# A change to a kernel

A Trainium2 kernel in raw Bass. Each change is traced through the code before it is run; then its result is given, and at the end why.

## The inputs

From the reference program:

~~~python
kernel_name = 'mk_perceiver_d2_seqx_r4_3cf217'
~~~

The reference program's inputs, by name, type and shape:

~~~text
x: float32 [128, 32, 256]
ctx_1024: float32 [128, 257, 256]
mask_BxSxS2_ik1: int32 [128, 32, 257]
L0_xattn_Wq: float32 [256, 256]
L0_xattn_bq: float32 [256]
L0_xattn_Wk: float32 [256, 256]
L0_xattn_bk: float32 [256]
L0_xattn_Wv: float32 [256, 256]
L0_xattn_bv: float32 [256]
L0_xattn_Wo: float32 [256, 256]
L0_xattn_bo: float32 [256]
L0_attn_W_in: float32 [512, 256]
L0_attn_conv_w: float32 [256, 3]
L0_attn_W_x: float32 [96, 256]
L0_attn_W_dt: float32 [256, 64]
L0_attn_b_dt: float32 [256]
L0_attn_A_log: float32 [256, 16]
L0_attn_D_param: float32 [256]
L0_attn_W_C: float32 [256, 16]
L0_attn_W_out: float32 [256, 256]
L0_ffn_w1: float32 [1024, 256]
L0_ffn_b1: float32 [1024]
L0_ffn_w2: float32 [256, 1024]
L0_ffn_b2: float32 [256]
L1_xattn_Wq: float32 [256, 256]
L1_xattn_Wk: float32 [256, 256]
L1_xattn_Wv: float32 [256, 256]
L1_xattn_Wo: float32 [256, 256]
L1_attn_w_qkv: float32 [256, 768]
L1_attn_w_proj: float32 [256, 256]
L1_attn_b_proj: float32 [256]
L1_ffn_switch_w: float32 [256, 8]
L1_ffn_switch_b: float32 [8]
L1_ffn_w1: float32 [8, 256, 1024]
L1_ffn_b1: float32 [8, 1024]
L1_ffn_w2: float32 [8, 1024, 256]
L1_ffn_b2: float32 [8, 256]
~~~

## The kernel

This version passes the check below. Parts that the changes do not touch are left out, as marked.

~~~python
from contextlib import ExitStack
import numpy as np
import concourse.bass as bass
from concourse import mybir
F32 = mybir.dt.float32
F16 = mybir.dt.float16
F8 = mybir.dt.float8e4
BF16 = mybir.dt.bfloat16
I32 = mybir.dt.int32
U32 = mybir.dt.uint32
ALU = mybir.AluOpType
ACT = mybir.ActivationFunctionType
AX = mybir.AxisListType
P = 128
D = 256
NB, T, S2 = 128, 32, 257
TOK = NB * T
NT = TOK // P
H, DH = 16, 16
GB = P // T
C = D // P
EPS = 1e-5
WS = 64.0
PS = 4096.0
BIG = 3.0e38
def wait(eng, sem, value):
    if isinstance(value, int) and value <= 0:
        return
    eng.wait_ge(sem, value)
# ... lines 30 to 32 left out
class Space:
    def __init__(self, nc, ctx, name):
        self.nc, self.ctx, self.name, self.numbers = nc, ctx, name, []
        ctx.callback(self.clear)
    def clear(self):
        if not self.numbers:
            return
        with self.nc.Block() as block:
            @block.sync
            def _(sync):
                first = None
                for n in sorted(self.numbers) + [None]:
                    if first is None:
                        first = last = n
                    elif n is not None and n == last + 1:
                        last = n
                    else:
                        sync.sem_clear(range(first, last + 1))
                        first = last = n
    def sb(self, name, shape, dt):
        return self.ctx.enter_context(self.nc.sbuf_tensor(f"{self.name}_{name}", shape, dt))
    def ps(self, name, shape, dt=F32):
        return self.ctx.enter_context(self.nc.psum_tensor(f"{self.name}_{name}", shape, dt))
    def sem(self, name):
# ... lines 57 to 130 stand in the diff
        ctxp = [(sb(f"ctxh{n}", [P, GB, C, S2], F16), sb(f"ctxl{n}", [P, GB, C, S2], F16)) for n in range(2)]
        mraw = sb("mraw", [P, GB, S2], I32)
        keep = [sb(f"keep{n}", [P, GB, S2], F32) for n in range(2)]
        xn = sb("xn", [P, D], F32)
# ... lines 135 to 163 left out
        SC = 0.25 / (WS * WS)
        PXS = 1.0 if soft else PS
        const_in, bias_ready, px_zeroed = sem("const_in"), sem("bias_ready"), sem("px_zeroed")
        ctx_in = [sem(f"ctx_in{n}") for n in range(2)]
# ... lines 168 to 174 stand in the diff
        k_mm, k_hi, k_lo = sem("k_mm"), sem("k_hi"), sem("k_lo")
        v_mm, v_hi, v_lo = sem("v_mm"), sem("v_hi"), sem("v_lo")
# ... lines 177 to 183 left out
        block = ctx.enter_context(nc.Block())
# ... lines 185 to 203 left out
        def _(sync):
            if soft:
                for t, k in ((bq, "q"), (bk, "k"), (bv, "v")):
                    sync.dma_start(t[:], d[pre + "b" + k]).then_inc(const_in, 16)
                sync.dma_start(bo[:], d[pre + "bo"].rearrange("(a n) -> a n", a=1).to_broadcast([P, D]))\
                    .then_inc(const_in, 16)
            def load(i, gp):
                g = i * 2 + gp
                wait(sync, ctx_split, g - 1)
                sync.dma_start(ctx32[gp][:], d["ctxT"][bass.ds(g, 1)].rearrange("a p j c s -> (a p) j c s"))\
                    .then_inc(ctx_in[gp], 16)
                if soft:
                    wait(sync, mask_used, g)
                    src = d["mask"][bass.ds(g * GB, GB)].rearrange("j q k -> q j k")
                    for h in range(4):
                        sync.dma_start(mraw[32 * h:32 * h + 32], src).then_inc(mask_in, 16)
            def body(i):
                for gp in range(2):
                    load(i, gp)
            run(sync, body)
        @block.gpsimd
        def _(pool):
# ... lines 226 to 230 left out
            def split(i, gp):
                g = i * 2 + gp
                hi, lo = ctxp[gp]
# ... lines 234 to 259 left out
            def norm(i, c):
# ... lines 261 to 279 left out
            def body(i):
                for c in range(8):
                    gp, j = c // 4, c % 4
                    if started(i, c, 1):
                        norm(i, c)
# ... lines 285 to 289 left out
            norm(LASTI, 8)
        @block.tensor
# ... lines 292 to 298 stand in the diff
            def queries(i, gp):
                g = i * 2 + gp
                pe.wait_ge(xn_lo, g + 1)
                for h in range(C):
                    last = mm_split(pe, psA[:, h * P:(h + 1) * P],
                                    [both(W["q"], lambda w: w[:, c, h * P:(h + 1) * P]) for c in range(C)],
                                    [both(xnp, lambda x: x[:, c, :]) for c in range(C)], True, True)
                last.then_inc(q_mm, 1)
            def row257(i, gp):
# ... lines 308 to 314 left out
                mm_split(pe, psA[0:96, :], [both(xk, lambda x: x[:, c, :]) for c in range(C)],
                         [both(W["v"], lambda w: w[:, c, :]) for c in range(C)], True, True).then_inc(vx_mm, 1)
# ... lines 317 to 325 left out
            def transpose257(i, c):
# ... lines 327 to 333 left out
                pe.transpose(psX, px[jp][:], con["ident"][:]).then_inc(pxT_mm, 1)
# ... lines 335 to 366 left out
            def pv257(i, c):
# ... lines 368 to 371 left out
                for j in ((c - 3) % GB, (c - 2) % GB):
                    for half in range(C):
                        at = ((j % 2) * C + half) * P
# ... lines 375 to 472 left out
        def _(act):
# ... lines 474 to 516 left out
            def probs(i, c):
                b, n, j = i * 8 + (c - 1), (c - 1) % 2, (c - 1) % GB
                if soft:
                    act.wait_ge(nm_ready, b + 1)
                    for h in range(4):
                        last = act.activation(prob[n][:, h, :], prob[n][:, h, :], ACT.Exp, bias=nm[n][:, h:h + 1],
                                              scale=SC, accum_out=sm[n][:, h:h + 1])
                    last.then_inc(exp_done, 1)
                else:
# ... lines 526 to 529 left out
                    act.activation(dst, psSx[:, 4 * j:4 * j + 4].unsqueeze(1).to_broadcast([P, 3, 4]), ACT.Sigmoid,
                                   scale=SC)
# ... lines 532 to 573 left out
        def _(dve):
            if soft:
                dve.wait_ge(const_in, 64)
                for t in (bq, bk, bv):
                    dve.tensor_scalar(t[:], t[:], WS, None, ALU.mult).then_inc(bias_ready, 1)
            else:
                for t in (bq, bk, bv):
                    dve.memset(t[:], 0.0).then_inc(bias_ready, 1)
            dve.wait_ge(bias_ready, 3)
# ... lines 583 to 589 stand in the diff
                dve.tensor_tensor(xnp[1][:].rearrange("p c t -> p (c t)"), psA,
                                  xnp[0][:].rearrange("p c t -> p (c t)"), ALU.subtract).then_inc(xn_lo, 1)
            def lo_q(i, gp):
                g = i * 2 + gp
                dve.wait_ge(q_hi, g + 1)
                for h in range(C):
                    last = dve.scalar_tensor_tensor(qp[1][:, h, :], psA[:, h * P:(h + 1) * P], bq[:, h:h + 1],
                                                    qp[0][:, h, :], ALU.add, ALU.subtract)
                last.then_inc(q_lo, 1)
            def lo_257(i, gp):
# ... lines 600 to 604 left out
                dve.tensor_tensor(vx3[32:64, :], psA[32:64, :], vx3[32:64, :], ALU.subtract).then_inc(vx_lo, 1)
                dve.wait_ge(vx_lo, g + 1)
                wait(dve, o_full, (g - 1) * 2)
                dve.tensor_tensor(vxm[gp][:], vx3[:].unsqueeze(1).to_broadcast([96, GB, D]),
                                  con["vmask"][:], ALU.mult).then_inc(vxm_ready, 1)
# ... lines 610 to 613 left out
            def softmax_max(i, c):
# ... lines 615 to 623 left out
                dve.scalar_tensor_tensor(prob[n][:, :, 256],
                                         keep[gp][:, j, 256:257].to_broadcast([P, 4]), NEG,
                                         psSx[:, 4 * j:4 * j + 4], ALU.add, ALU.min).then_inc(s_min, 1)
# ... lines 627 to 668 left out
            def extract(i, c):
# ... lines 670 to 673 left out
                src = psO[:].rearrange("p (n h t) -> p n h t", h=4, t=T)
# ... lines 675 to 748 left out
            extract(LASTI, 9)
# ... lines 750 to 763 stand in the diff
        xn = sb("xn", [P, D], F32)
# ... lines 765 to 767 left out
        psX = ps("psX", [P, 512])
# ... lines 769 to 775 stand in the diff
        block = ctx.enter_context(nc.Block())
        LASTI = NI - 1
        def run(eng, body):
            body(0)
            with eng.Fori(1, LASTI) as i:
# ... lines 781 to 787 left out
        def _(sync):
            sync.dma_start(w2[:], d["L0_ffn_w2"].rearrange("(k p) o -> p k o", p=P)).then_inc(const_in, 16)
            sync.dma_start(b1[:], d["L0_ffn_b1"]).then_inc(const_in, 16)
            sync.dma_start(b2[:], d["L0_ffn_b2"].rearrange("(a n) -> a n", a=1).to_broadcast([P, D])).then_inc(const_in, 16)
        @block.tensor
# ... lines 793 to 799 stand in the diff
                last.then_inc(xnT_mm, 1)
            def hidden(i, c, k):
                gp = c // SPAN
                pe.wait_ge(xn_lo, i * 8 + (gp + 1) * SPAN)
                done = i * 16 + (gp * HC + k)
                wait(pe, h_done, done - 3)
                prods = [p for cc in range(C) for p in split_products(
                    (W1[0][:, cc, k * P:(k + 1) * P], W1[1][:, cc, k * P:(k + 1) * P]),
# ... lines 808 to 835 left out
        def _(act):
            act.wait_ge(const_in, 48)
            def hi_xn(i, c):
                n, gp, t = i * 8 + c, (c // SPAN) % 2, c % SPAN
                act.wait_ge(xnT_mm, n + 1)
                wait(act, h_mm, (i * 2 + c // SPAN - 1) * HC)
                act.activation(xnp[gp][0][:, :, t * P:(t + 1) * P], psX[:, 0:D].rearrange("p (c t) -> p c t", c=C),
                               ACT.Copy).then_inc(xn_hi, 1)
            def relu(i, c, k):
                gp = c // SPAN
                done = i * 16 + (gp * HC + k)
                wait_apart(act, h_mm, done + 1, act_passed)
# ... lines 848 to 861 left out
        def _(dve):
            dve.wait_ge(const_in, 48)
            dve.tensor_copy(w2q[:], w2[:], saturate=False).then_inc(wq_ready, 1)
            dve.tensor_copy(b2q[:], b2[:]).then_inc(wq_ready, 1)
            def lo_xn(i, c):
                n, gp, t = i * 8 + c, (c // SPAN) % 2, c % SPAN
                dve.wait_ge(xn_hi, n + 1)
                dve.tensor_tensor(xnp[gp][1][:, :, t * P:(t + 1) * P], psX[:, 0:D].rearrange("p (c t) -> p c t", c=C),
                                  xnp[gp][0][:, :, t * P:(t + 1) * P], ALU.subtract).then_inc(xn_lo, 1)
# ... lines 871 to 877 stand in the diff
                wait(dve, x_done, n - 1)
                dve.tensor_tensor(y16[c % 2][:], psY[c % 2][:, 0:D], b2q[:], ALU.add).then_inc(y_done, 1)
                dve.wait_ge(y_done, n + 1)
                row = xres[:, bass.ds(n * D, D)]
                dve.tensor_tensor(row, row, y16[c % 2][:], ALU.add).then_inc(x_done, 1)
# ... lines 883 to 892 left out
                        residual(i, c)
# ... lines 894 to 900 stand in the diff
    YS = 1.0 / 32
    with ExitStack() as ctx:
        sp = Space(nc, ctx, "m0")
        sb, ps, sem = sp.sb, sp.ps, sp.sem
        pre = "L0_attn_"
        Win = (sb("winh", [P, C, 2 * D], F16), sb("winl", [P, C, 2 * D], F16))
# ... lines 907 to 913 stand in the diff
        xn = sb("xn", [P, 2, D], F32)
# ... lines 915 to 931 left out
        b_dram = nc.dram_tensor("m0_b", (2, NS * ST), F32, kind="Internal").ap()
# ... lines 933 to 939 stand in the diff
        bp_out, bbc_in = [sem(f"bp_out{n}") for n in range(2)], [sem(f"bbc_in{n}") for n in range(2)]
# ... lines 941 to 946 left out
        block = ctx.enter_context(nc.Block())
# ... lines 948 to 955 left out
        def flat(t):
            return t[:].rearrange("p c t -> p (c t)")
        @block.sync
        def _(sync):
            for t, k in ((conv_w, "conv_w"), (b_dt, "b_dt"), (d_par, "D_param"), (a_log, "A_log")):
                sync.dma_start(t[:], d[pre + k]).then_inc(const_in, 16)
            def spread_b(i, c):
                n, turn = i * U + c, c % 2
                wait_apart(sync, bp_done, n + 1, sync_passed)
                sync.dma_start(b_dram[turn].rearrange("(n t) -> n t", n=NS), bp[turn][R:R + NS, :])\
                    .then_inc(bp_out[turn], 16)
                wait_apart(sync, bp_out[turn], (i * 2 + c // 2 + 1) * 16, sync_passed)
                wait_apart(sync, bx_done, (n - 1) * 2, sync_passed)
                sync.dma_start(Bbc[turn][:].rearrange("p n t -> p (n t)"),
                               b_dram[turn].rearrange("(a n) -> a n", a=1).to_broadcast([P, NS * ST]))\
                    .then_inc(bbc_in[turn], 16)
            def body(i):
                for c in range(U):
                    spread_b(i, c)
            run(sync, body)
        @block.gpsimd
        def _(pool):
            for h in range(C):
                pool.memset(A[h][:], 0.0).then_inc(zeroed, 1)
            def drive(i, c, h):
                n = i * U + c
                pool.wait_ge(bbc_in[c % 2], (i * 2 + c // 2 + 1) * 16)
                pool.wait_ge(u_done, n + 1)
                wait(pool, s_mm, n * 2 + (h - 1))
                pool.tensor_tensor(S[h][:], Bbc[c % 2][:], u[c % U][:, h, :].unsqueeze(1).to_broadcast([P, NS, ST]),
                                   ALU.mult).then_inc(bx_done, 1)
            drive(0, 0, 0)
            def body(i):
                for c in range(U):
                    drive(i, c, 1)
                    if exists(i, c, 1):
                        drive(i + (c + 1) // U, (c + 1) % U, 0)
            run(pool, body)
        @block.tensor
        def _(pe):
            def products(out, lhs, rhs):
                prods = [p for a, b in zip(lhs, rhs) for p in split_products(a, b)]
                for m, (a, b) in enumerate(prods):
                    last = pe.matmul(out, a, b, start=m == 0, stop=m == len(prods) - 1)
                return last
            def part(pair, f):
# ... lines 1002 to 1008 stand in the diff
                        last = pe.transpose(psX[:, k * ST + t * P:k * ST + (t + 1) * P], xn[:, t, k * P:(k + 1) * P],
                                            con["ident"][:])
                last.then_inc(xnT_mm, 1)
# ... lines 1012 to 1035 left out
            def dt_c(i, c):
# ... lines 1037 to 1040 left out
                for rows, out, done in ((slice(0, R), psDt, dt_mm), (slice(R, 96), psCm, c_mm)):
# ... lines 1042 to 1046 left out
                    last.then_inc(done, 1)
# ... lines 1048 to 1173 left out
        def _(dve):
            dve.wait_ge(rate_exp, 1)
            dve.tensor_scalar(rate[:], rate[:], -1.0, None, ALU.mult).then_inc(rate_ready, 1)
            def ln(i, c):
# ... lines 1178 to 1184 stand in the diff
                dve.tensor_tensor(flat(xnp[1]), psX[:], flat(xnp[0]), ALU.subtract).then_inc(xn_lo, 1)
            def conv(i, c):
# ... lines 1187 to 1190 left out
                src = [psC[:, h * ST:(h + 1) * ST].rearrange("p (b t) -> p b t", t=T) for h in range(C)]
                for h in range(C):
                    dve.tensor_scalar(bt[h], src[h], conv_w[:, h, 1:2], None, ALU.mult).then_inc(cv_step, 1)
                for k, (to, fr) in enumerate(((slice(1, T), slice(0, T - 1)), (slice(0, T - 1), slice(1, T)))):
                    for h in range(C):
                        dve.wait_ge(cv_step, n * 6 + (2 * k + h + 1))
                        dve.scalar_tensor_tensor(bt[h][:, :, to], src[h][:, :, fr], conv_w[:, h, 2 * k:2 * k + 1],
                                                 bt[h][:, :, to], ALU.mult, ALU.add).then_inc(cv_step, 1)
            def lo_xs(i, c):
                n = i * U + c
                dve.wait_ge(xs_hi, n + 1)
                dve.tensor_tensor(xsp[1][:], xs[c % U][:], xsp[0][:], ALU.subtract).then_inc(xs_lo, 1)
# ... lines 1203 to 1207 left out
            def dt_u(i, c):
# ... lines 1209 to 1211 left out
                dve.scalar_tensor_tensor(dt[c % U][:], sp_r[:], 1e-5, sp_a[:], ALU.add, ALU.add).then_inc(dt_done, 1)
# ... lines 1213 to 1222 left out
            def read_out(i, c):
# ... lines 1224 to 1237 left out
                dve.scalar_tensor_tensor(yp[1][:], y[:], YS, yp[0][:], ALU.mult, ALU.subtract).then_inc(y_lo, 1)
            def residual(i, c):
# ... lines 1240 to 1243 left out
                dve.scalar_tensor_tensor(o[:], psO[:], 1.0 / (YS * WS), zs[turn][:], ALU.mult, ALU.mult).then_inc(o_done, 1)
                dve.wait_ge(o_done, n + 1)
                row = xres[:, bass.ds(n * (2 * D), 2 * D)]
                dve.tensor_tensor(row, row, o[:], ALU.add).then_inc(x_done, 1)
# ... lines 1248 to 1270 left out
                    if exists(i, c, 3):
                        ln(i + (c + 3) // U, (c + 3) % U)
# ... lines 1273 to 1279 stand in the diff
    with ExitStack() as ctx:
        sp = Space(nc, ctx, "a1")
# ... lines 1282 to 1288 stand in the diff
        xn = sb("xn", [P, 2, D], F32)
        (xnp,) = parts("xn", [P, C, ST], 1)
# ... lines 1291 to 1296 left out
        o = sb("o", [P, C * GB, T], F32)
        (obp,) = parts("ob", [P, C, P], 1)
# ... lines 1299 to 1305 stand in the diff
        s_mm, s_add, s_max, s_sub, exp_done = (sem(k) for k in ("s_mm", "s_add", "s_max", "s_sub", "exp_done"))
        s_sum, r_ready, p_norm, t_mm, pt_hi, pt_lo = (sem(k) for k in ("s_sum", "r_ready", "p_norm", "t_mm", "pt_hi", "pt_lo"))
        pv_mm, o_part, o_ext, ob_hi, ob_lo = (sem(k) for k in ("pv_mm", "o_part", "o_ext", "ob_hi", "ob_lo"))
        y_mm, x_first, x_done = sem("y_mm"), sem("x_first"), sem("x_done")
        block = ctx.enter_context(nc.Block())
# ... lines 1311 to 1318 left out
        def flat(t):
# ... lines 1320 to 1323 left out
        def _(sync):
            sync.dma_start(b_proj[:], d["L1_attn_b_proj"].rearrange("(a n) -> a n", a=1).to_broadcast([P, D]))\
                .then_inc(const_in, 16)
        @block.gpsimd
        def _(pool):
# ... lines 1329 to 1337 left out
            def sub(i, c):
                g = i * 2 * U + c
                pool.wait_ge(s_max, g + 1)
                pool.tensor_tensor(prob[c % 2][:], prob[c % 2][:], mx[c % 2][:].unsqueeze(2).to_broadcast([P, V4 * GB, T]),
                                   ALU.subtract).then_inc(s_sub, 1)
            def norm(i, c):
# ... lines 1344 to 1369 left out
        def _(pe):
            def products(out, lhs, rhs):
                prods = [p for a, b in zip(lhs, rhs) for p in split_products(a, b)]
                for m, (a, b) in enumerate(prods):
                    last = pe.matmul(out, a, b, start=m == 0, stop=m == len(prods) - 1)
                return last
            def part(pair, f):
# ... lines 1377 to 1383 stand in the diff
                        last = pe.transpose(psXV[:, k * ST + t * P:k * ST + (t + 1) * P], xn[:, t, k * P:(k + 1) * P],
                                            con["ident"][:])
                last.then_inc(xnT_mm, 1)
            def qk(i, c, first, psum, taken, ahead, done):
# ... lines 1388 to 1394 left out
                last.then_inc(done, 1)
# ... lines 1396 to 1429 left out
            def attend(i, c):
# ... lines 1431 to 1435 left out
                for v in range(V4):
                    half = slice(v % 2 * 64, v % 2 * 64 + 64)
                    for j in range(GB):
                        at = v // 2 * 512 + j * P
# ... lines 1440 to 1470 left out
        def _(act):
# ... lines 1472 to 1497 left out
            def hi_pT(i, c):
# ... lines 1499 to 1501 left out
                act.activation(flat(pT[0][:]), psT[:], ACT.Copy, scale=PS).then_inc(pt_hi, 1)
            def hi_ob(i, c):
# ... lines 1504 to 1506 left out
                act.activation(flat(obp[0][:]), flat(o[:]), ACT.Copy, scale=1.0 / PS).then_inc(ob_hi, 1)
# ... lines 1508 to 1525 left out
        def _(dve):
            dve.wait_ge(const_in, 16)
            def ln(i, c):
# ... lines 1529 to 1535 stand in the diff
                dve.tensor_tensor(flat(dst[1][:]), psum[:], flat(dst[0][:]), ALU.subtract).then_inc(done, 1)
            def lo_xn(i, c):
                lo(i, c, xn_hi, xnp, psXV, xn_lo)
            def lo_q(i, c):
                lo(i, c, q_hi, qp[c % 2], psQK, q_lo)
            def lo_k(i, c):
                lo(i, c, k_hi, K[c % 2], psQK, k_lo)
# ... lines 1543 to 1560 left out
            def sum_recip(i, c):
                g = i * 2 * U + c
                dve.wait_ge(exp_done, g + 1)
                dve.tensor_reduce(sm[c % 2][:], prob[c % 2][:], AX.X, ALU.add).then_inc(s_sum, 1)
# ... lines 1565 to 1571 left out
            def extract(i, c):
# ... lines 1573 to 1575 left out
                src = psO[:].rearrange("p (n h t) -> p n h t", h=4, t=T)
# ... lines 1577 to 1587 left out
            def residual(i, c):
# ... lines 1589 to 1591 left out
                dve.scalar_tensor_tensor(row, psY[:, 0:D], 1.0 / (WS * WS), row, ALU.mult, ALU.add).then_inc(x_first, 1)
                dve.wait_ge(x_first, g + 1)
                dve.tensor_tensor(row, row, b_proj[:], ALU.add).then_inc(x_done, 1)
# ... lines 1595 to 1600 left out
            def body(i):
                for c in range(2 * U):
# ... lines 1603 to 1616 left out
                    lo_ob(i, c)
                    if c % 2 and exists(i, c // 2, 3, 1):
# ... lines 1619 to 1625 stand in the diff
    PIECE = C * F
    PROB, ID, MEAN, RSTD, ROW = D, D + 1, D + 2, D + 3, D + 4
    assert FC * D == PIECE and SLOTS == 39
    with ExitStack() as ctx:
        sp = Space(nc, ctx, "e1")
        sb = sp.sb
        W = (sb("wh", [P, 2 * E * PIECE], F16), sb("wl", [P, 2 * E * PIECE], F16))
# ... lines 1633 to 1641 stand in the diff
    with ExitStack() as ctx:
        sp = Space(nc, ctx, "e1r")
        sb, ps, sem = sp.sb, sp.ps, sp.sem
        stage = [sb(f"stage{n}", [P, PIECE], F32) for n in range(2)]
        sw, s_bias = sb("sw", [P, C, E], F32), sb("s_bias", [P, E], F32)
        tri, ones, desc, slot, tokid = (sb(k, [P, n], t) for k, n, t in (
            ("tri", P, F32), ("ones", P, F32), ("desc", E, F32), ("slot", SLOTS, F32), ("tokid", NT + 1, I32)))
        consts = {"tri": tri, "ones": ones, "desc": desc, "slot": slot, "tokid": tokid}
        pad = sb("pad", [P, ROW], F32)
        xn = sb("xn", [P, D], F32)
        xnT = [sb(f"xnT{n}", [P, D], F32) for n in range(2)]
        meta = sb("meta", [P, NT, 4], F32)
        lg, ex, oh = sb("lg", [P, NT, E], F32), sb("ex", [P, NT, E], F32), sb("oh", [P, NT, E], F32)
        m1, m2 = sb("m1", [P, NT], F32), sb("m2", [P, NT], F32)
        tot, inc, go_on = sb("tot", [P, E, NT], F32), sb("inc", [P, E, NT], F32), sb("go_on", [P, E, NT], F32)
        cnt, cnt_i, till, off = sb("cnt", [P, E], F32), sb("cnt_i", [P, E], I32), sb("till", [P, E], F32), sb("off", [P, E], F32)
        cmp, own = sb("cmp", [P, SLOTS, E], F32), sb("own", [P, SLOTS], F32)
        place = sb("place", [P, NT], U32)
        row = [sb(f"row{n}", [P, ROW], F32) for n in range(4)]
        idx = [sb(f"idx{n}", [P, 1], U32) for n in range(4)]
        psX, psL, psR = ps("psX", [P, 512]), ps("psL", [P, 512]), ps("psR", [P, 512])
# ... lines 1663 to 1670 stand in the diff
        block = ctx.enter_context(nc.Block())
        LASTI = NPIECE // 2 - 1
        def run(eng, body):
            body(0)
            with eng.Fori(1, LASTI) as i:
# ... lines 1676 to 1678 left out
        def _(sync):
            sync.dma_start(sw[:], d["L1_ffn_switch_w"].rearrange("(c p) e -> p c e", p=P)).then_inc(const_in, 16)
            sync.dma_start(s_bias[:], d["L1_ffn_switch_b"].rearrange("(a n) -> a n", a=1).to_broadcast([P, E]))\
                .then_inc(const_in, 16)
            sync.dma_start(b1[:], d["L1_ffn_b1"]).then_inc(const_in, 16)
            sync.dma_start(b2[:], d["L1_ffn_b2"].rearrange("(a e) n -> a (e n)", a=1).to_broadcast([P, E * D]))\
                .then_inc(const_in, 16)
            for name, tile in consts.items():
                sync.dma_start(tile[:], d["rt_" + name]).then_inc(const_in, 16)
            def body(i):
                for c in range(2):
                    wait_apart(sync, w_lo, i * 2 + (c - 1), passed)
                    sync.dma_start(stage[c][:], d["L1_ffn_w"][bass.ds(i * 2 + c, 1)].rearrange("a p n -> (a p) n"))\
                        .then_inc(w_in[c], 16)
            run(sync, body)
        @block.tensor
        def _(pe):
# ... lines 1696 to 1702 stand in the diff
                last.then_inc(xnT_mm, 1)
            def logits(i, c):
                t = i * 4 + c
                pe.wait_ge(xnT_done, t + 1)
                for k in range(C):
                    last = pe.matmul(psL[:, bass.ds(t * E, E)], xnT[c % 2][:, k * P:(k + 1) * P], sw[:, k, :],
                                     start=k == 0, stop=k == C - 1)
                last.then_inc(l_mm, 1)
            def body(i):
                for c in range(4):
                    transpose(i, c)
                    logits(i, c)
            run(pe, body)
            pe.wait_ge(oh_ready, 1)
            picked = oh[:].rearrange("p t e -> p (t e)")
            pe.matmul(psR[:, 0:NT * E], tri[:], picked, start=True, stop=True)
            pe.matmul(psR[:, NT * E:], ones[:], picked, start=True, stop=True).then_inc(r_mm, 1)
        @block.scalar
        def _(act):
            def hi_w(i, c):
                act.wait_ge(w_in[c], i * 16 + 16)
                act.activation(W[0][:, bass.ds((i * 2 + c) * PIECE, PIECE)], stage[c][:], ACT.Copy, scale=WS).then_inc(w_hi, 1)
            def take(i, c):
                t = i * 4 + c
                act.wait_ge(xnT_mm, t + 1)
                wait(act, l_mm, t - 1)
                act.activation(xnT[c % 2][:], psX[:, 0:D], ACT.Copy).then_inc(xnT_done, 1)
            def body(i):
                for c in range(2):
                    take(i, 2 * c)
                    take(i, 2 * c + 1)
                    hi_w(i, c)
            run(act, body)
            act.wait_ge(step, 3)
            act.activation(ex[:], lg[:], ACT.Exp).then_inc(e_done, 1)
            def copy_x(i, c):
                wait(act, placed[c], i * 16)
                act.activation(row[c][:, 0:D], xres[:, bass.ds((i * 4 + c) * D, D)], ACT.Copy).then_inc(x_copied, 1)
            def body(i):
                for c in range(4):
                    copy_x(i, c)
            run(act, body)
        @block.vector
        def _(dve):
            dve.wait_ge(const_in, 144)
            dve.memset(pad[:, 0:D + 4], 0.0).then_inc(pad_ready, 1)
            dve.wait_ge(pad_ready, 1)
            dve.tensor_copy(pad[:, ID:ID + 1].bitcast(I32), tokid[:, NT:NT + 1]).then_inc(pad_ready, 1)
            dve.memset(go_on[:], 1.0).then_inc(pad_ready, 1)
# ... lines 1752 to 1765 stand in the diff
                at = bass.ds(n * PIECE, PIECE)
                dve.scalar_tensor_tensor(W[1][:, at], stage[c][:], WS, W[0][:, at], ALU.mult, ALU.subtract).then_inc(w_lo, 1)
# ... lines 1768 to 1774 left out
            def did(ins):
                ins.then_inc(step, 1)
                k[0] += 1
                dve.wait_ge(step, k[0])
            def over_e(t):
                return t[:].unsqueeze(2).to_broadcast([P, NT, E])
            dve.wait_ge(l_mm, NT)
# ... lines 1782 to 1830 left out
        def _(pool):
            pool.wait_ge(pad_ready, 2)
            pool.dma_start(rows_dram.rearrange("(s p) f -> p s f", p=P),
                           pad[:].unsqueeze(1).to_broadcast([P, SLOTS, ROW])).then_inc(pad_out, 16)
            pool.wait_ge(pad_out, 16)
            def put(i, c):
                t = i * 4 + c
                wait_apart(pool, x_copied, t + 1, pool_passed)
                wait_apart(pool, meta_copied, t * 2 + 2, pool_passed)
                pool.indirect_dma_start(rows_dram, bass.IndirectOffsetOnAxis(ap=idx[c][:], axis=0), row[c][:], None)\
                    .then_inc(placed[c], 16)
            def body(i):
                for c in range(4):
                    put(i, c)
            run(pool, body)
            for c in range(4):
                pool.wait_ge(placed[c], 16 * NT // 4)
def expert_tiles(nc, con, W, b1, b2, owner, rows_dram, out):
    SLOTS, PIECE, FC, U = owner.shape[1], 2048, 8, 4
    PROB, ID, MEAN, RSTD, ROW = D, D + 1, D + 2, D + 3, D + 4
    with ExitStack() as ctx:
        sp = Space(nc, ctx, "e1t")
        sb, ps, sem = sp.sb, sp.ps, sp.sem
        row = [sb(f"row{n}", [P, ROW], F32) for n in range(U)]
        xn = [sb(f"xn{n}", [P, D], F32) for n in range(2)]
# ... lines 1856 to 1864 left out
        xn_done, xnT_mm, xn_hi, xn_lo = sem("xn_done"), sem("xnT_mm"), sem("xn_hi"), sem("xn_lo")
        h_mm, g_done, hid_hi, hid_lo = sem("h_mm"), sem("g_done"), sem("hid_hi"), sem("hid_lo")
        y_mm, y_taken, o_done = sem("y_mm"), sem("y_taken"), sem("o_done")
        passed, pool_passed, act_passed, pe_passed, dve_passed = (sem(k) for k in (
            "passed", "pool_passed", "act_passed", "pe_passed", "dve_passed"))
        block = ctx.enter_context(nc.Block())
# ... lines 1871 to 1878 left out
        def at(i, c, off):
# ... lines 1880 to 1883 left out
        def _(sync):
            def load(i, c):
                s = i * U + c
                wait_apart(sync, put[c], i * 16, passed)
                sync.dma_start(row[c][:], rows_dram[bass.ds(s * P, P)]).then_inc(row_in[c], 16)
            def body(i):
                for c in range(U):
                    if exists(i, c, 0):
                        load(i, c)
            run(sync, body)
# ... lines 1894 to 1988 left out
        def _(dve):
# ... lines 1990 to 1995 left out
            def lo_xn(i, c):
                s = i * U + c
                dve.wait_ge(xn_hi, s + 1)
                dve.tensor_tensor(xnp[c % 2][1][:].rearrange("p c t -> p (c t)"), psX[:, 0:D],
                                  xnp[c % 2][0][:].rearrange("p c t -> p (c t)"), ALU.subtract).then_inc(xn_lo, 1)
# ... lines 2001 to 2006 left out
            def finish(i, c):
# ... lines 2008 to 2011 left out
                dve.scalar_tensor_tensor(yb[:], psY[c % 2][:, 0:D], 1.0 / WS, b2[:, bass.ds(e * D, D)],
                                         ALU.mult, ALU.add).then_inc(y_taken, 1)
# ... lines 2014 to 2020 left out
            def body(i):
                for c in range(U):
# ... lines 2023 to 2029 left out
                    if exists(i, c, -1):
                        finish(*at(i, c, -1))
            run(dve, body)
def program(nc, d, out, phases):
    with ExitStack() as ctx:
        sp = Space(nc, ctx, "all")
        xres = sp.sb("xres", [P, NT * D], F32)
# ... lines 2037 to 2042 stand in the diff
            def _(sync):
                sync.dma_start(xres[:].rearrange("p (g f) -> p g f", f=D),
                               d["x"].rearrange("(g p) f -> p g f", p=P)).then_inc(x_in, 16)
                for name, tile in con.items():
                    sync.dma_start(tile[:], d["con_" + name]).then_inc(con_in, 16)
# ... lines 2048 to 2054 stand in the diff
            @block.sync
            def _(sync):
                sync.dma_start(out[0:TOK].rearrange("(g p) f -> p g f", p=P),
# ... lines 2058 to 2069 stand in the diff
    p = np.arange(P)
    mask8 = (p[:, None] // DH == np.arange(8)[None, :]).astype(np.float16)
# ... lines 2072 to 2085 left out
def layouts(inputs):
    a = {k: np.asarray(v) for k, v in inputs.items()}
    ctx = a.pop("ctx_1024")
# ... lines 2089 to 2104 left out
    E = w1.shape[0]
# ... lines 2106 to 2121 left out
~~~

## The check

Each version is built for the chip and then run in the instruction-level simulator with its race detector on. The run must end, and the outputs must be finite and agree with the reference within bounds. A version can fail by a data race, a semaphore race, a deadlock, NaN or inf, wrong values, a read of memory that it has not written, or a refusal by the build. The simulator fills memory that was never written with NaN and refuses most reads of bytes that still belong to an earlier tile.

## Change 1, to the kernel above

~~~diff
--- before.py
+++ after.py
@@ -57,74 +57,79 @@
         sem = self.ctx.enter_context(self.nc.semaphore(f"{self.name}_{name}"))
         self.numbers.append(sem.num)
         return sem
-def load_split_weights(nc, name, pairs):
-    with ExitStack() as ctx:
-        sp = Space(nc, ctx, name)
-        width = max(h.shape[1] * h.shape[2] for _, h, _, _ in pairs)
-        stage = [sp.sb(f"stage{n}", [P, width], F32) for n in range(2)]
-        landed = [sp.sem(f"landed{n}") for n in range(2)]
-        hi_done, lo_done = sp.sem("hi_done"), sp.sem("lo_done")
-        block = ctx.enter_context(nc.Block())
-        def view(n):
-            _, h, _, _ = pairs[n]
-            k, c, o = h.shape
-            return stage[n % 2][0:k, 0:c * o].rearrange("p (c o) -> p c o", c=c)
-        @block.sync
-        def _(sync):
-            for n, (w, h, _, _) in enumerate(pairs):
-                wait(sync, lo_done, n - 1)
-                src = w.rearrange("(c p) o -> p c o", p=h.shape[0])
-                sync.dma_start(view(n), src).then_inc(landed[n % 2], 16)
-        @block.scalar
-        def _(act):
-            for n, (_, h, _, scale) in enumerate(pairs):
-                act.wait_ge(landed[n % 2], 16 * (n // 2 + 1))
-                act.activation(h[:], view(n), ACT.Copy, scale=scale).then_inc(hi_done, 1)
-        @block.vector
-        def _(dve):
-            for n, (_, h, lo, scale) in enumerate(pairs):
-                dve.wait_ge(landed[n % 2], 16 * (n // 2 + 1))
-                dve.wait_ge(hi_done, n + 1)
-                dve.scalar_tensor_tensor(lo[:], view(n), scale, h[:], ALU.mult, ALU.subtract).then_inc(lo_done, 1)
 def wait_apart(eng, sem, value, passed):
     if isinstance(value, int) and value <= 0:
         return
     eng.wait_ge(sem, value)
     if not isinstance(value, int):
         eng.sem_inc(passed, 1)
-class LayerNorm:
-    STEPS = 14
+def begin_layer(nc, name, xres, norm, pairs):
+    with ExitStack() as ctx:
+        sp = Space(nc, ctx, name)
+        stage = [sp.sb(f"stage{n}", list(h.shape), F32) for n, (_, h, _, _) in enumerate(pairs)]
+        landed = [sp.sem(f"landed{n}") for n in range(len(pairs))]
+        hi_done, lo_done = sp.sem("hi_done"), sp.sem("lo_done")
+        statistics = Statistics(sp)
+        block = ctx.enter_context(nc.Block())
+        @block.sync
+        def _(sync):
+            for n, (w, h, _, _) in enumerate(pairs):
+                sync.dma_start(stage[n][:], w.rearrange("(c p) o -> p c o", p=h.shape[0])).then_inc(landed[n], 16)
+        @block.scalar
+        def _(act):
+            for n, (_, h, _, scale) in enumerate(pairs):
+                act.wait_ge(landed[n], 16)
+                act.activation(h[:], stage[n][:], ACT.Copy, scale=scale).then_inc(hi_done, 1)
+        @block.vector
+        def _(dve):
+            statistics(dve, xres, norm)
+            for n, (_, h, lo, scale) in enumerate(pairs):
+                dve.wait_ge(landed[n], 16)
+                dve.wait_ge(hi_done, n + 1)
+                dve.scalar_tensor_tensor(lo[:], stage[n][:], scale, h[:], ALU.mult, ALU.subtract).then_inc(lo_done, 1)
+            dve.wait_ge(lo_done, len(pairs))
+class Statistics:
     def __init__(self, sp):
-        self.stats, self.mv, self.passed = sp.sb("ln_stats", [P, 6], F32), sp.sb("ln_mv", [P, 2], F32), sp.sem("ln_passed")
-        self.v, self.y, self.t, self.u = (sp.sb(f"ln_{k}", [P, 1], F32) for k in "vytu")
-        self.step, self.stats_in = sp.sem("ln_step"), sp.sem("ln_stats_in")
-    def __call__(self, dve, n, xrow, out):
+        self.stats, self.mv = sp.sb("ln_stats", [P, NT * 6], F32), sp.sb("ln_mv", [P, NT, 2], F32)
+        self.v, self.t, self.u = (sp.sb(f"ln_{k}", [P, NT], F32) for k in "vtu")
+        self.counted, self.step = sp.sem("ln_counted"), sp.sem("ln_step")
+    def __call__(self, dve, xres, norm):
         k = [0]
         def did(ins):
             ins.then_inc(self.step, 1)
             k[0] += 1
-            dve.wait_ge(self.step, n * self.STEPS + k[0])
-        v, y, t, u = (z[:] for z in (self.v, self.y, self.t, self.u))
-        dve.bn_stats(self.stats[:], xrow).then_inc(self.stats_in, 1)
-        wait_apart(dve, self.stats_in, n + 1, self.passed)
-        did(dve.bn_aggr(self.mv[:], self.stats[:]))
-        did(dve.tensor_scalar(v, self.mv[:, 1:2], EPS, None, ALU.add))
+            dve.wait_ge(self.step, k[0])
+        with dve.Fori(0, NT - 1) as g:
+            dve.bn_stats(self.stats[:, bass.ds(g * 6, 6)], xres[:, bass.ds(g * D, D)]).then_inc(self.counted, 1)
+        dve.wait_ge(self.counted, NT)
+        for g in range(NT - 1):
+            dve.bn_aggr(self.mv[:, g, :], self.stats[:, g * 6:(g + 1) * 6])
+        did(dve.bn_aggr(self.mv[:, NT - 1, :], self.stats[:, (NT - 1) * 6:]))
+        v, y, t, u = self.v[:], norm["rstd"][:], self.t[:], self.u[:]
+        did(dve.tensor_copy(norm["mean"][:], self.mv[:, :, 0]))
+        did(dve.tensor_scalar(v, self.mv[:, :, 1], EPS, None, ALU.add))
         did(dve.tensor_scalar(t.bitcast(I32), v.bitcast(I32), 1, None, ALU.logical_shift_right))
         did(dve.tensor_scalar(y.bitcast(I32), t.bitcast(I32), -1.0, float(0x5f3759df), ALU.mult, ALU.add))
         for _ in range(3):
-            did(dve.scalar_tensor_tensor(t, y, v, y, ALU.mult, ALU.mult))
+            did(dve.tensor_tensor(t, y, y, ALU.mult))
+            did(dve.tensor_tensor(t, t, v, ALU.mult))
             did(dve.tensor_scalar(u, t, -0.5, 1.5, ALU.mult, ALU.add))
             did(dve.tensor_tensor(y, y, u, ALU.mult))
-        did(dve.tensor_scalar(out, xrow, self.mv[:, 0:1], y, ALU.subtract, ALU.mult))
-        assert k[0] == self.STEPS
-def cross_attention(nc, d, xres, con, layer):
+class LayerNorm:
+    def __init__(self, sp, xres, norm):
+        self.xres, self.norm, self.done = xres, norm, sp.sem("xn_done")
+    def __call__(self, dve, g, out):
+        at = bass.ds(g, 1)
+        dve.tensor_scalar(out, self.xres[:, bass.ds(g * D, D)], self.norm["mean"][:, at], self.norm["rstd"][:, at],
+                          ALU.subtract, ALU.mult).then_inc(self.done, 1)
+def cross_attention(nc, d, xres, con, norm, layer):
     soft = layer == 0
     with ExitStack() as ctx:
         sp = Space(nc, ctx, f"x{layer}")
         sb, ps, sem = sp.sb, sp.ps, sp.sem
         pre = f"L{layer}_xattn_"
         W = {k: (sb(f"w{k}h", [P, C, D], F16), sb(f"w{k}l", [P, C, D], F16)) for k in "qkvo"}
-        load_split_weights(nc, f"x{layer}w", [(d[pre + "W" + k], *W[k], WS) for k in "qkvo"])
+        begin_layer(nc, f"x{layer}w", xres, norm, [(d[pre + "W" + k], *W[k], WS) for k in "qkvo"])
         bq, bk, bv = (sb(f"b{k}", [P, C], F32) for k in "qkv")
         bo = sb("bo", [P, D], F32)
         ctx32 = [sb(f"ctx32_{n}", [P, GB, C, S2], F32) for n in range(2)]
@@ -168,7 +173,7 @@
         mask_in, mask_used = sem("mask_in"), sem("mask_used")
         pool_passed = sem("pool_passed")
         ctx_hi, ctx_split, xk_ready = sem("ctx_hi"), sem("ctx_split"), sem("xk_ready")
-        norm_tile = LayerNorm(sp)
+        norm_tile = LayerNorm(sp, xres, norm)
         xnT_mm, xn_hi, xn_lo = sem("xnT_mm"), sem("xn_hi"), sem("xn_lo")
         q_mm, q_hi, q_lo, qbd_ready = sem("q_mm"), sem("q_hi"), sem("q_lo"), sem("qbd_ready")
         vx_mm, vx_hi, vx_lo, vxm_ready = sem("vx_mm"), sem("vx_hi"), sem("vx_lo"), sem("vxm_ready")
@@ -292,7 +297,7 @@
         def _(pe):
             def xnT(i, gp):
                 g = i * 2 + gp
-                pe.wait_ge(norm_tile.step, g * norm_tile.STEPS + norm_tile.STEPS)
+                pe.wait_ge(norm_tile.done, g + 1)
                 for c in range(C):
                     last = pe.transpose(psA[:, c * P:(c + 1) * P], xn[:, c * P:(c + 1) * P], con["ident"][:])
                 last.then_inc(xnT_mm, 1)
@@ -583,7 +588,7 @@
             def ln(i, gp):
                 g = i * 2 + gp
                 wait(dve, xnT_mm, g)
-                norm_tile(dve, g, xres[:, bass.ds(g * D, D)], xn[:])
+                norm_tile(dve, g, xn[:])
             def lo_xn(i, gp):
                 g = i * 2 + gp
                 dve.wait_ge(xn_hi, g + 1)
@@ -750,14 +755,14 @@
             to_ob(LASTI, 1)
             lo_ob(LASTI, 1)
             residual(LASTI, 1)
-def quantized_ffn(nc, d, xres, con):
+def quantized_ffn(nc, d, xres, con, norm):
     SPAN, HC = 4, 8
     NI = NT // 8
     with ExitStack() as ctx:
         sp = Space(nc, ctx, "f0")
         sb, ps, sem = sp.sb, sp.ps, sp.sem
         W1 = (sb("w1h", [P, C, 1024], F16), sb("w1l", [P, C, 1024], F16))
-        load_split_weights(nc, "f0w", [(d["L0_ffn_w1"], *W1, WS)])
+        begin_layer(nc, "f0w", xres, norm, [(d["L0_ffn_w1"], *W1, WS)])
         w2, w2q = sb("w2", [P, HC, D], F32), sb("w2q", [P, HC, D], F8)
         b1 = sb("b1", [P, HC], F32)
         b2, b2q = sb("b2", [P, D], F32), sb("b2q", [P, D], F16)
@@ -769,7 +774,7 @@
         psH = [ps(f"psH{n}", [P, 512]) for n in range(4)]
         psY = [ps(f"psY{n}", [P, 512]) for n in range(2)]
         const_in, wq_ready = sem("const_in"), sem("wq_ready")
-        norm_tile = LayerNorm(sp)
+        norm_tile = LayerNorm(sp, xres, norm)
         xnT_mm, xn_hi, xn_lo = sem("xnT_mm"), sem("xn_hi"), sem("xn_lo")
         act_passed, pe_passed = sem("act_passed"), sem("pe_passed")
         h_mm, h_done, y_mm, y_done, x_done = sem("h_mm"), sem("h_done"), sem("y_mm"), sem("y_done"), sem("x_done")
@@ -793,7 +798,7 @@
         def _(pe):
             def xnT(i, c):
                 n = i * 8 + c
-                pe.wait_ge(norm_tile.step, n * norm_tile.STEPS + norm_tile.STEPS)
+                pe.wait_ge(norm_tile.done, n + 1)
                 wait(pe, xn_lo, n)
                 for k in range(C):
                     last = pe.transpose(psX[:, k * P:(k + 1) * P], xn[:, k * P:(k + 1) * P], con["ident"][:])
@@ -871,7 +876,7 @@
             def ln(i, c):
                 n = i * 8 + c
                 wait(dve, xnT_mm, n)
-                norm_tile(dve, n, xres[:, bass.ds(n * D, D)], xn[:])
+                norm_tile(dve, n, xn[:])
             def residual(i, c):
                 n = i * 8 + (c - SPAN)
                 dve.wait_ge(y_mm, n + 1)
@@ -894,7 +899,7 @@
             run(dve, body)
             for c in range(8, 8 + SPAN):
                 residual(LASTI, c)
-def state_space(nc, d, xres, con):
+def state_space(nc, d, xres, con, norm):
     NS, R = 16, 64
     ST = 2 * P
     NST, U = TOK // ST, 4
@@ -907,7 +912,7 @@
         Wx = (sb("wxh", [P, C, 96], F16), sb("wxl", [P, C, 96], F16))
         WdC = (sb("wdch", [96, 1, D], F16), sb("wdcl", [96, 1, D], F16))
         Wout = (sb("wouth", [P, C, D], F16), sb("woutl", [P, C, D], F16))
-        load_split_weights(nc, "m0w", [(d[pre + "W_in"], *Win, WS), (d[pre + "W_x"], *Wx, WS),
+        begin_layer(nc, "m0w", xres, norm, [(d[pre + "W_in"], *Win, WS), (d[pre + "W_x"], *Wx, WS),
                                        (d[pre + "W_dtC"], *WdC, WS), (d[pre + "W_out"], *Wout, WS)])
         conv_w, b_dt, d_par = sb("conv_w", [P, C, 3], F32), sb("b_dt", [P, C], F32), sb("d_par", [P, C], F32)
         a_log, rate = sb("a_log", [P, C, NS], F32), sb("rate", [P, C, NS], F32)
@@ -933,7 +938,7 @@
         psX, psC, psZ, psPB = ps("psX", [P, 512]), ps("psC", [P, 512]), ps("psZ", [P, 512]), ps("psPB", [P, 512])
         psDt, psCm, psS, psO = ps("psDt", [P, 512]), ps("psCm", [P, 512]), ps("psS", [P, 512]), ps("psO", [P, 512])
         const_in, rate_exp, rate_ready, zeroed = sem("const_in"), sem("rate_exp"), sem("rate_ready"), sem("zeroed")
-        norm_tile = LayerNorm(sp)
+        norm_tile = LayerNorm(sp, xres, norm)
         xnT_mm, xn_hi, xn_lo, xc_mm, z_mm, zs_done = (sem(k) for k in ("xnT_mm", "xn_hi", "xn_lo", "xc_mm", "z_mm", "zs_done"))
         cv_step, xs_done, xs_hi, xs_lo = sem("cv_step"), sem("xs_done"), sem("xs_hi"), sem("xs_lo")
         pb_mm, pb_hi, pb_lo, bp_done = sem("pb_mm"), sem("pb_hi"), sem("pb_lo"), sem("bp_done")
@@ -1002,7 +1007,7 @@
                 return (f(pair[0]), f(pair[1]))
             def xnT(i, c):
                 n = i * U + c
-                pe.wait_ge(norm_tile.step, (n * 2 + 2) * norm_tile.STEPS)
+                pe.wait_ge(norm_tile.done, n * 2 + 2)
                 wait(pe, xn_lo, n)
                 for k in range(C):
                     for t in range(2):
@@ -1178,7 +1183,7 @@
                 n = i * U + c
                 wait(dve, xnT_mm, n)
                 for t in range(2):
-                    norm_tile(dve, n * 2 + t, xres[:, bass.ds(n * (2 * D) + t * D, D)], xn[:, t, :])
+                    norm_tile(dve, n * 2 + t, xn[:, t, :])
             def lo_xn(i, c):
                 n = i * U + c
                 dve.wait_ge(xn_hi, n + 1)
@@ -1273,7 +1278,7 @@
             run(dve, body)
             read_out(LASTI, U)
             residual(LASTI, U)
-def self_attention(nc, d, xres, con):
+def self_attention(nc, d, xres, con, norm):
     ST, NST = 2 * P, NT // 2
     U, V4 = 4, H // 4
     SC = 0.25 / (WS * WS)
@@ -1282,7 +1287,7 @@
         sb, ps, sem = sp.sb, sp.ps, sp.sem
         Wqkv = (sb("wqkvh", [P, C, 3 * D], F16), sb("wqkvl", [P, C, 3 * D], F16))
         Wp = (sb("wph", [P, C, D], F16), sb("wpl", [P, C, D], F16))
-        load_split_weights(nc, "a1w", [(d["L1_attn_w_qkv"], *Wqkv, WS), (d["L1_attn_w_proj"], *Wp, WS)])
+        begin_layer(nc, "a1w", xres, norm, [(d["L1_attn_w_qkv"], *Wqkv, WS), (d["L1_attn_w_proj"], *Wp, WS)])
         b_proj = sb("b_proj", [P, D], F32)
         def parts(name, shape, turns):
             return [(sb(f"{name}h{n}", shape, F16), sb(f"{name}l{n}", shape, F16)) for n in range(turns)]
@@ -1299,7 +1304,7 @@
         psXV, psQK, psT, psY = (ps(k, [P, 512]) for k in ("psXV", "psQK", "psT", "psY"))
         psS, psO = ps("psS", [P, 2, 512]), ps("psO", [P, 1024])
         const_in = sem("const_in")
-        norm_tile = LayerNorm(sp)
+        norm_tile = LayerNorm(sp, xres, norm)
         xnT_mm, xn_hi, xn_lo = sem("xnT_mm"), sem("xn_hi"), sem("xn_lo")
         q_mm, q_hi, q_lo, qbd_ready = (sem(k) for k in ("q_mm", "q_hi", "q_lo", "qbd_ready"))
         k_mm, k_hi, k_lo, v_mm, v_hi, v_lo = (sem(k) for k in ("k_mm", "k_hi", "k_lo", "v_mm", "v_hi", "v_lo"))
@@ -1377,7 +1382,7 @@
                 return (f(pair[0]), f(pair[1]))
             def xnT(i, c):
                 n = i * U + c
-                pe.wait_ge(norm_tile.step, (n * 2 + 2) * norm_tile.STEPS)
+                pe.wait_ge(norm_tile.done, n * 2 + 2)
                 wait(pe, v_lo, n)
                 for k in range(C):
                     for t in range(2):
@@ -1529,7 +1534,7 @@
                 n = i * U + c
                 wait(dve, xnT_mm, n)
                 for t in range(2):
-                    norm_tile(dve, n * 2 + t, xres[:, bass.ds(n * (2 * D) + t * D, D)], xn[:, t, :])
+                    norm_tile(dve, n * 2 + t, xn[:, t, :])
             def lo(i, c, hi_done, dst, psum, done):
                 n = i * U + c
                 dve.wait_ge(hi_done, n + 1)
@@ -1619,7 +1624,7 @@
                         ln(i + (c // 2 + 3) // U, (c // 2 + 3) % U)
             run(dve, body)
             residual(LASTI, 2 * U)
-def experts(nc, d, xres, con, out):
+def experts(nc, d, xres, con, norm, out):
     E, F = 8, 1024
     FC = F // P
     SLOTS = (TOK + E * (P - 1)) // P
@@ -1633,9 +1638,9 @@
         b1, b2 = sb("b1", [P, E * FC], F32), sb("b2", [P, E * D], F32)
         owner = sb("owner", [P, SLOTS], I32)
         rows_dram = nc.dram_tensor("e1_rows", (SLOTS * P, ROW), F32, kind="Internal").ap()
-        sort_tokens(nc, d, xres, con, W, b1, b2, owner, rows_dram)
+        sort_tokens(nc, d, xres, con, norm, W, b1, b2, owner, rows_dram)
         expert_tiles(nc, con, W, b1, b2, owner, rows_dram, out)
-def sort_tokens(nc, d, xres, con, W, b1, b2, owner, rows_dram):
+def sort_tokens(nc, d, xres, con, norm, W, b1, b2, owner, rows_dram):
     E, SLOTS, PIECE = 8, owner.shape[1], 2048
     PROB, ID, MEAN, RSTD, ROW = D, D + 1, D + 2, D + 3, D + 4
     NPIECE = 2 * E
@@ -1663,8 +1668,9 @@
         const_in, pad_ready, pad_out = sem("const_in"), sem("pad_ready"), sem("pad_out")
         w_in = [sem(f"w_in{n}") for n in range(2)]
         w_hi, w_lo = sem("w_hi"), sem("w_lo")
-        norm_tile = LayerNorm(sp)
-        kept, xnT_mm, xnT_done, l_mm = sem("kept"), sem("xnT_mm"), sem("xnT_done"), sem("l_mm")
+        norm_tile = LayerNorm(sp, xres, norm)
+        statistics = Statistics(sp)
+        xnT_mm, xnT_done, l_mm = sem("xnT_mm"), sem("xnT_done"), sem("l_mm")
         step, e_done, oh_ready, r_mm = sem("step"), sem("e_done"), sem("oh_ready"), sem("r_mm")
         passed, pool_passed, x_copied, meta_copied = sem("passed"), sem("pool_passed"), sem("x_copied"), sem("meta_copied")
         placed = [sem(f"placed{n}") for n in range(4)]
@@ -1696,7 +1702,7 @@
             pe.wait_ge(const_in, 144)
             def transpose(i, c):
                 t = i * 4 + c
-                pe.wait_ge(norm_tile.step, t * norm_tile.STEPS + norm_tile.STEPS)
+                pe.wait_ge(norm_tile.done, t + 1)
                 wait(pe, xnT_done, t)
                 for k in range(C):
                     last = pe.transpose(psX[:, k * P:(k + 1) * P], xn[:, k * P:(k + 1) * P], con["ident"][:])
@@ -1752,14 +1758,13 @@
             dve.wait_ge(pad_ready, 3)
             dve.memset(go_on[:, :, 0:1], 0.0).then_inc(pad_ready, 1)
             dve.tensor_copy(meta[:, :, 1].bitcast(I32), tokid[:, 0:NT]).then_inc(pad_ready, 1)
+            statistics(dve, xres, norm)
+            dve.tensor_copy(meta[:, :, 2], norm["mean"][:]).then_inc(pad_ready, 1)
+            dve.tensor_copy(meta[:, :, 3], norm["rstd"][:]).then_inc(pad_ready, 1)
             def ln(i, c):
                 t = i * 4 + c
                 wait(dve, xnT_mm, t)
-                wait_apart(dve, kept, t * 2, passed)
-                norm_tile(dve, t, xres[:, bass.ds(t * D, D)], xn[:])
-                flat = meta[:].rearrange("p t k -> p (t k)")
-                dve.tensor_copy(flat[:, bass.ds(t * 4 + 2, 1)], norm_tile.mv[:, 0:1]).then_inc(kept, 1)
-                dve.tensor_copy(flat[:, bass.ds(t * 4 + 3, 1)], norm_tile.y[:]).then_inc(kept, 1)
+                norm_tile(dve, t, xn[:])
             def lo_w(i, c):
                 n = i * 2 + c
                 dve.wait_ge(w_hi, n + 1)
@@ -2037,6 +2042,7 @@
         con = {"ident": sp.sb("ident", [P, P], F32), "mask8": sp.sb("mask8", [P, 8], F16),
                "mask4h": sp.sb("mask4h", [P, 4], F16), "row4": sp.sb("row4", [P, GB], F32), "phi": sp.sb("phi", [P, T], F32),
                "mask4": sp.sb("mask4", [P, 4], F32), "vmask": sp.sb("vmask", [96, GB, D], F16)}
+        norm = {k: sp.sb(k, [P, NT], F32) for k in ("mean", "rstd")}
         con_in, x_in, x_out = sp.sem("con_in"), sp.sem("x_in"), sp.sem("x_out")
         with nc.Block() as block:
             @block.sync
@@ -2048,7 +2054,7 @@
                 sync.wait_ge(x_in, 16)
                 sync.wait_ge(con_in, 16 * len(con))
         for phase in phases:
-            LAYERS[phase](nc, d, xres, con, out)
+            LAYERS[phase](nc, d, xres, con, norm, out)
         if phases[-1] == "e1":
             return
         with nc.Block() as block:
@@ -2058,12 +2064,12 @@
                                xres[:].rearrange("p (g f) -> p g f", f=D)).then_inc(x_out, 16)
                 sync.wait_ge(x_out, 16)
 LAYERS = {
-    "x0": lambda nc, d, x, con, out: cross_attention(nc, d, x, con, 0),
-    "m0": lambda nc, d, x, con, out: state_space(nc, d, x, con),
-    "f0": lambda nc, d, x, con, out: quantized_ffn(nc, d, x, con),
-    "x1": lambda nc, d, x, con, out: cross_attention(nc, d, x, con, 1),
-    "a1": lambda nc, d, x, con, out: self_attention(nc, d, x, con),
-    "e1": lambda nc, d, x, con, out: experts(nc, d, x, con, out),
+    "x0": lambda nc, d, x, con, norm, out: cross_attention(nc, d, x, con, norm, 0),
+    "m0": lambda nc, d, x, con, norm, out: state_space(nc, d, x, con, norm),
+    "f0": lambda nc, d, x, con, norm, out: quantized_ffn(nc, d, x, con, norm),
+    "x1": lambda nc, d, x, con, norm, out: cross_attention(nc, d, x, con, norm, 1),
+    "a1": lambda nc, d, x, con, norm, out: self_attention(nc, d, x, con, norm),
+    "e1": lambda nc, d, x, con, norm, out: experts(nc, d, x, con, norm, out),
 }
 ORDER = ("x0", "m0", "f0", "x1", "a1", "e1")
 def constants():
~~~

### Trace

1. Hunks in order.
- `load_split_weights` becomes `begin_layer`: one `stage` tile and one `landed` semaphore per weight, plus a `Statistics` call on the Vector queue.
- `Statistics` is new: `ln_stats` [P, 192], `ln_mv` [P, 32, 2], three [P, 32] tiles, `ln_counted`, `ln_step`.
- `LayerNorm` shrinks to one `tensor_scalar` that increments `xn_done`.
- x0/x1, f0, m0, a1 pass `norm`, and PE waits on `done` with g+1, n+1 or 2n+2.
- `sort_tokens` calls `statistics` inside its own block, drops `kept`, and fills `meta` columns 2 and 3 from `norm`.
- `program` allocates `mean` and `rstd`, [P, 32] F32; the `LAYERS` lambdas carry `norm`.

2. `begin_layer`, weights. Sync issues every DMA with no wait. Each has its own stage tile and its own semaphore, so a wait for 16 means that DMA alone has landed. ScalarE writes `h` and increments `hi_done`; Vector waits `landed[n]` and `hi_done` n+1, then writes `lo`. No stage is reused, so dropping `wait(sync, lo_done, n - 1)` loses nothing. WdC has h.shape[0] = 96, giving a stage [96, 1, 256] and p=96: shapes match. W_in is [P, 2, 512]. The f0 stage takes 8192 bytes, a1's take 6144 + 2048. They are released when `begin_layer` returns, before the phase's large tiles.

3. `Statistics`, the loop. `dve.Fori(0, NT - 1)` increments `counted` once a trip, then `dve.wait_ge(self.counted, NT)` asks for 32. Is the end included? If not, trips are g = 0..30, the count stops at 31 and Vector waits for ever. The printed evidence is the older `run`: `body(0)`, then `Fori(1, LASTI)`. In sort_tokens LASTI = 7, and `dve.wait_ge(l_mm, NT)` needs 32 increments at four per body, so eight bodies. With the end included, 1 + 7 = 8. With it excluded, 1 + 6 = 7, and a peeled `body(LASTI)` would have to stand in the three lines left out after the loop. Those lines have room for it, so the print does not settle this. The new code is coherent only under the inclusive reading: 32 `bn_stats`, a wait for 32, and `bn_aggr` for 0..30 plus 31. The Trainium skill does not say. This stays the chief uncertainty.

4. Loop addresses: trip 0 writes columns 0..5, trip 15 columns 90..95, trip 31 columns 186..191; xres reads run 0..255 up to 7936..8191. All are inside the tiles and disjoint. The wait for 32 covers all of them before the first `bn_aggr`.

5. The 31 plain `bn_aggr` have no increment; the last goes through `did`. Does step >= 1 cover the earlier ones? "TensorE: Matmul & The Clock Gate" in the Trainium skill calls the Vector queue strict FIFO, and the last instruction's completion increment follows those in front. They write disjoint pairs of `mv`, so nothing between them needs a wait. Then `tensor_copy` to mean reads `mv[:, :, 0]` after that wait, and `tensor_scalar` reads `mv[:, :, 1]`.

6. The Newton chain. t = v >> 1, y = magic - t, then three times t = y·y, t = t·v, u = 1.5 - 0.5t, y = y·u. That is the old formula with the three-factor product split in two. Each step waits on its own completion. Steps number 1 + 2 + 2 + 12 = 17, and k counts from zero in each fresh `Space`, so no stale offset arises. `norm["rstd"]` is written by the magic step before any read.

7. Statistics over the whole residual at layer start: does a tile get stale values? In f0, `residual` n writes only row n*D and needs y_mm of n, which needs tile n's normalised input. Row n is thus unmodified between the statistics and ln(n). In m0 and a1 a supertile n covers rows 2n and 2n+1, and `ln` calls g = 2n and 2n+1: same rows. The next layer recomputes. Values agree.

8. `LayerNorm` call. It reads mean and rstd at `bass.ds(g, 1)`, two [P,1] F32 scalars of one dtype, legal for VectorE, after the last `did` wait. Input, scalars and output are SBUF tiles starting at partition 0. Increments on `done`: tile 0 gives 1; in m0 n=0 gives 2, n=7 gives 16, n=15 gives 32. PE waits 2n+2 = 2, 16, 32. f0 waits n+1: 1, 16, 32. Before the overwrite, `wait(dve, xnT_mm, n)` holds for PE's earlier transposes. The producers and waits pair exactly.

9. Reuse of `mean`/`rstd` across phases: all readers are Vector instructions, and the next writer is Vector in a later block. Nothing else reads them.

10. `sort_tokens`. Before the statistics `pad_ready` counts 5; the two new copies make 7. Pool waits for 2, and the in-order increments make 2 mean the first two. The local waits for 1 and 3 stand before the additions. `meta` columns 2 and 3 are written ahead of the loop and read far later, after `did` waits on later Vector work. The removed `kept` loses its printed wait too; a use in lines 1782 to 1830 cannot be seen. `passed` is still used by sync alone, as a counter that no printed line waits on.

11. Space in sort_tokens, bytes: xres 32768, con 2744, norm 256, W 131072, b1 256, b2 8192, owner 156: 175444. Stages 16384: 191828. sw 64, s_bias 32, tri and ones 1024, desc 32, slot 156, tokid 132, pad 1044, xn 1024, xnT 2048, meta 512, lg/ex/oh 3072, m1/m2 256, tot/inc/go_on 3072, cnt/cnt_i/till/off 128, cmp 1248, own 156, place 128, rows 4176, idx 16: 18320, so 210148. Statistics add 768 + 256 + 384 = 1408: 211556. The limit is about 208 KiB = 212992. Rounding small tiles to 32 bytes costs roughly 300 more. It fits with about 1 KiB left.

12. expert_tiles gains only 256 bytes; its total cannot be formed. PSUM is unchanged everywhere.

13. Weighing. No ordering or value fault was found. The first possible failure is step 3's loop count, a hang if the end is excluded; next comes the tight space of step 11. The riskiest new access is the first `bn_aggr` read of `ln_stats`, closed by `dve.wait_ge(self.counted, NT)` when the loop runs 32 trips. The inclusive reading matches both the new code's own consistency and `Fori(1, LASTI)`, so the forecast is a pass.

Verdict before the run: it passes the check (chance of passing: 73 in 100).

### Result

The version deadlocked.

~~~text
DeadlockException: Deadlock detected!
simulate(): machine quiescent with 17 timeline(s) still parked — deadlock:
  core 0 I-114: parked on SemWait { wait: SyncWait { sync_type: semaphore, id: 109, ant_name: Some("x0w_ln_counted"), wait_mode: sem_ge_imm, wait_value: Some(32), wait_reg: None }, receive_overhead_ns: 7 }
  core 0 I-196: parked on SemWait { wait: SyncWait { sync_type: semaphore, id: 97, ant_name: Some("barrier_Pool_Activation_PE_DVE_SP_release"), wait_mode: sem_ge_imm, wait_value: Some(1), wait_reg: None }, receive_overhead_ns: 4 }
  core 0 I-198: parked on SemWait { wait: SyncWait { sync_type: semaphore, id: 97, ant_name: Some("barrier_Pool_Activation_PE_DVE_SP_release"), wait_mode: sem_ge_imm, wait_value: Some(1), wait_reg: None }, receive_overhead_ns: 12 }
[cut]
~~~

## Trying a fix

Step 3's end-excluded reading is the fault: I-114 waits for 32 on `x0w_ln_counted`, but `dve.Fori(0, NT - 1)` makes 31 trips. I-196 and I-198 are parked at a barrier release. The repair must supply trip 31, whose columns `bn_aggr` also reads; lowering the wait would not.

~~~diff
--- before.py
+++ after.py
@@ -100,5 +100,5 @@
             k[0] += 1
             dve.wait_ge(self.step, k[0])
-        with dve.Fori(0, NT - 1) as g:
+        with dve.Fori(0, NT) as g:
             dve.bn_stats(self.stats[:, bass.ds(g * 6, 6)], xres[:, bass.ds(g * D, D)]).then_inc(self.counted, 1)
         dve.wait_ge(self.counted, NT)
~~~

With the end excluded, g runs 0 to 31: 32 increments meet the wait, and trip 31 fills columns 186 to 191 from the residual's last 256 columns, inside both tiles. The one edit serves `begin_layer` and `sort_tokens`. No space or semaphore is added. The run stopped in the first layer, so later faults may be hidden, chiefly around `meta` after `kept` was dropped; the printed waits make that less likely than a pass. Chance of passing: 88 in 100.

The patched version passed the check.

The pass confirms that the missing 32nd trip was the fault and that no second one lay behind it in the check; the patched version was not run on a chip. The patch cures it: tile 31 gets its statistics, the wait keeps its count, and no order is added or part of the change given up. The dropped `kept` and the single-tile `LayerNorm` passed only with the rest, so no run proves them alone.

## Why change 1 failed

The deciding rule is that `Fori` excludes its end. It comes from the runs: changing this bound alone turned the deadlock into a pass. Before the change the statistics had no loop of their own: each `LayerNorm` call issued one `bn_stats` and waited for `n + 1`. A chip would be harmed too (not run): the Trainium skill's "Debugging Trainium Hangs" names unsatisfiable semaphore waits as a cause of kernel hangs.

The trace in hindsight. Step 3 asked the right question and worked out the failure exactly, then left it open; step 13 resolved it by the new code's "own consistency". That is circular, since the new loop was what stood under test. Its other support, `Fori(1, LASTI)`, was the evidence that step 3 had just found undecided.

The printed code leaned towards an excluded end, though the deciding line is left out. In `sort_tokens`, `LASTI = NPIECE // 2 - 1` is 7, and `dve.wait_ge(l_mm, NT)` needs eight bodies of four. `body(0)` plus `Fori(1, LASTI)` gives eight only if the end is included or the last body is peeled. Three lines are left out between the `Fori` line and `def _(sync):`. A loop body and the `@block.sync` decorator likely take two, and the third fits a peeled `body(LASTI)`. Step 3 said there was room for that call but did not count what else must fit.

In the failing version step 4's trip 31 therefore never happens, and the wait for 32 on which the step rests never passes; in the patched version the step holds. The space worry of step 11 did not materialise, and the kernel built. Its sum is 20 bytes too high: `ROW` is D + 4 = 260, so `pad` and each `row` tile take 1040 bytes, not 1044, and the total is 211536.

To carry over. When a change adds a hardware loop whose increments feed a fixed wait, establish from the loop's definition or from existing loops printed in full whether the end is excluded, then count the increments against the wait; never take the new loop's agreement with its own wait as evidence.
